# A change to a kernel

A Trainium2 kernel in Tile for eight cores. Each change is traced through the code before it is run; then its result is given, and at the end why.

## The inputs

From the reference program:

~~~python
kernel_name = 'mk_seq_postln_d1_jaxref_r8_7a7bdb'
~~~

The reference program's inputs, by name, type and shape, before any split over the cores:

~~~text
L0_attn_x: bfloat16 [4, 1024, 128]
L0_attn_time_decay: bfloat16 [128]
L0_attn_time_first: bfloat16 [128]
L0_attn_time_mix_k: bfloat16 [1, 1, 128]
L0_attn_time_mix_v: bfloat16 [1, 1, 128]
L0_attn_time_mix_r: bfloat16 [1, 1, 128]
L0_attn_W_key: bfloat16 [128, 128]
L0_attn_W_value: bfloat16 [128, 128]
L0_attn_W_receptance: bfloat16 [128, 128]
L0_attn_W_output: bfloat16 [128, 128]
L0_ffn_centroids: bfloat16 [8, 128]
L0_ffn_routing_bias: bfloat16 [8]
L0_ffn_Wfc_r: bfloat16 [8, 512, 128]
L0_ffn_Wproj_r: bfloat16 [8, 128, 512]
L0_ffn_Wfc_sh: bfloat16 [2, 512, 128]
L0_ffn_Wproj_sh: bfloat16 [2, 128, 512]
~~~

## The kernel

This version passes the check below.

~~~python
import concourse.bass as bass
import concourse.tile as tile
from concourse import mybir
BF = mybir.dt.bfloat16
F32 = mybir.dt.float32
I32 = mybir.dt.int32
ALU = mybir.AluOpType
ACT = mybir.ActivationFunctionType
ENG = mybir.EngineType
ALL8 = ("core_a", "core_b", "hbm")
GROUPS = [list(range(8))]
T = 512
NG = 4
C = 128
NC = T // C
RCLAMP = 40.0
def input_shard_spec():
    return {
        "L0_attn_x": (("core_a", "core_b"), None, None),
        "L0_ffn_Wfc_r": (ALL8, None, None),
        "L0_ffn_Wproj_r": (ALL8, None, None),
        "L0_ffn_Wfc_sh": (None, ALL8, None),
        "L0_ffn_Wproj_sh": (None, None, ALL8),
    }
def kernel(tc, ins, outs):
    nc = tc.nc
    V, S, P_, G = nc.vector, nc.scalar, nc.tensor, nc.gpsimd
    out = outs[0]
    x = ins["L0_attn_x"]
    def vec(n):
        t = ins["L0_attn_" + n]
        v = t[0, 0, :] if len(t.shape) == 3 else t[:]
        return v.rearrange("(p o) -> p o", o=1)
    with (
        tc.sbuf_pool(name="const", bufs=1) as cp,
        tc.sbuf_pool(name="work", bufs=1) as wp,
        tc.sbuf_pool(name="hbuf", bufs=4) as hb_pool,
        tc.sbuf_pool(name="small", bufs=2) as sp,
        tc.psum_pool(name="pup", bufs=3) as pu,
        tc.psum_pool(name="pone", bufs=5) as po,
        tc.manual_schedule(engines={ENG.PE, ENG.DVE, ENG.Activation, ENG.Pool, ENG.SP}),
    ):
        def const(shape, dt, name):
            return cp.tile(shape, dt, name=name)
        def one(shape, dt, name):
            return po.tile(shape, dt, name=name, tag="one")
        def upt(shape, dt, name):
            return pu.tile(shape, dt, name=name, tag="up")
        x0 = const([128, NG, 128], BF, "x0")
        x1h = const([128, NG, 128], BF, "x1h")
        wraw = const([128, 4, 128], BF, "wraw")
        vecs = {n: const([128, 1], BF, n) for n in ("time_decay", "time_first", "time_mix_k", "time_mix_v", "time_mix_r")}
        pidt = const([128, 1], I32, "pidt")
        fraw = const([128, 5, 128], BF, "fraw")
        praw = const([128, 5, 128], BF, "praw")
        craw = const([8, 128], BF, "craw")
        biasb = const([128, 8], BF, "biasb")
        ident = const([128, 128], BF, "ident")
        identf = const([128, 128], F32, "identf")
        ramp = const([128, T], F32, "ramp")
        epsb = const([128, 1], F32, "epsb")
        mhalf = const([128, 1], F32, "mhalf")
        S.dma_start(out=x0[:], in_=x[0, 0:T, :].rearrange("(p g) c -> p g c", g=NG))
        nc.sync.dma_start(out=wraw[:, 0, :], in_=ins["L0_attn_W_key"][:, :])
        nc.sync.dma_start(out=vecs["time_decay"][:], in_=vec("time_decay"))
        nc.sync.dma_start(out=vecs["time_mix_k"][:], in_=vec("time_mix_k"))
        S.dma_start(out=x1h[:], in_=x[0, T : 2 * T, :].rearrange("(p g) c -> p g c", g=NG))
        S.preload_act_table_set("natural_log_exp_and_others")
        G.memset(ident[:], 0.0)
        G.affine_select(
            out=ident[:], in_=ident[:], compare_op=ALU.not_equal, fill=1.0, base=0,
            pattern=[[-1, 128]], channel_multiplier=1,
        )
        G.dma_start(out=pidt[:], in_=nc.partition_id_tensor[:, :].partition_broadcast(128))
        G.iota(ramp[:], [[-1, T]], base=T - 1, channel_multiplier=0, allow_small_or_imprecise_dtypes=True)
        G.dma_start(out=fraw[:, 0:4, :], in_=ins["L0_ffn_Wfc_r"][0].rearrange("(k p) d -> p k d", p=128))
        G.dma_start(out=fraw[:, 4, :], in_=ins["L0_ffn_Wfc_sh"][:, :, :].rearrange("n f d -> (n f) d"))
        G.dma_start(
            out=praw[:, 4, :].rearrange("d (n f) -> d n f", n=2),
            in_=ins["L0_ffn_Wproj_sh"][:, :, :].rearrange("n d f -> d n f"),
        )
        nc.sync.dma_start(out=wraw[:, 1, :], in_=ins["L0_attn_W_value"][:, :])
        nc.sync.dma_start(out=vecs["time_mix_v"][:], in_=vec("time_mix_v"))
        nc.sync.dma_start(out=vecs["time_first"][:], in_=vec("time_first"))
        nc.sync.dma_start(out=praw[:, 0:4, :], in_=ins["L0_ffn_Wproj_r"][0].rearrange("d (k f) -> d k f", k=4))
        nc.sync.dma_start(out=wraw[:, 2, :], in_=ins["L0_attn_W_receptance"][:, :])
        nc.sync.dma_start(out=vecs["time_mix_r"][:], in_=vec("time_mix_r"))
        nc.sync.dma_start(out=wraw[:, 3, :], in_=ins["L0_attn_W_output"][:, :])
        G.dma_start(out=craw[:], in_=ins["L0_ffn_centroids"][:, :])
        G.dma_start(
            out=biasb[:], in_=ins["L0_ffn_routing_bias"][:].rearrange("(o e) -> o e", o=1).partition_broadcast(128)
        )
        xpT = const([128, T + 1], BF, "xpT")
        xoT = const([128, T + 1], BF, "xoT")
        dz = const([128, T], BF, "dz")
        V.memset(dz[:], 0.0)
        V.memset(xpT[:, 0:1], 0.0)
        V.memset(epsb[:], 1e-5)
        V.memset(mhalf[:], -0.5)
        spin = upt([128, T], F32, "spin")
        def warm(n):
            for _ in range(n):
                P_.matmul(spin[:], dz[:, 0:128], dz[:], start=True, stop=True)
        G.memset(identf[:], 0.0)
        G.affine_select(
            out=identf[:], in_=identf[:], compare_op=ALU.not_equal, fill=1.0, base=0,
            pattern=[[-1, 128]], channel_multiplier=1,
        )
        mixf = {n: const([128, 2], F32, "mixf" + n) for n in "kvr"}
        def mix(n, eng):
            eng.tensor_copy(mixf[n][:, 0:1], vecs["time_mix_" + n][:])
            eng.tensor_scalar(mixf[n][:, 1:2], vecs["time_mix_" + n][:], -1.0, 1.0, op0=ALU.mult, op1=ALU.add)
        w1 = {n: const([128, 128], BF, "w1" + n) for n in "kvr"}
        w2 = {n: const([128, 128], BF, "w2" + n) for n in "kvr"}
        wo = const([128, 128], BF, "wo")
        def wtrans(i, name):
            tp = one([128, 128], BF, "tpw" + name)
            P_.transpose(tp[:], wraw[:, i, :], ident[:])
            return tp
        def wscale(n, tp, eng):
            for w, i in ((w1, 0), (w2, 1)):
                if eng is V:
                    V.tensor_scalar(w[n][:], tp[:], mixf[n][:, i : i + 1], None, op0=ALU.mult)
                else:
                    S.activation(w[n][:], tp[:], ACT.Copy, scale=mixf[n][:, i : i + 1])
        def proj(n, src, name):
            ps = one([128, T], F32, name)
            P_.matmul(ps[:], w1[n][:], src[:, 1 : T + 1], start=True, stop=False)
            P_.matmul(ps[:], w2[n][:], src[:, 0:T], start=False, stop=True)
            return ps
        def untok(dst, tp):
            S.copy(dst[:, 1:].rearrange("c (p g) -> c p g", g=NG), tp[:].rearrange("c (g p) -> c p g", g=NG))
        f = const([128, 1], F32, "f")
        nf = const([128, 1], F32, "nf")
        ob = const([128, 1], F32, "ob")
        fi = const([128, 1], I32, "fi")
        i0 = const([128, 128], BF, "i0")
        i1 = const([128, 128], BF, "i1")
        wcol = const([128, 1], F32, "wcol")
        rampw = const([128, T], F32, "rampw")
        warm(6)
        tpx = upt([128, T], BF, "tpx")
        for g in range(NG):
            P_.transpose(tpx[:, g * 128 : (g + 1) * 128], x0[:, g, :], ident[:])
        tpk = wtrans(0, "k")
        S.activation(wcol[:], vecs["time_decay"][:], ACT.Exp)
        untok(xpT, tpx)
        V.tensor_scalar(fi[:], pidt[:], 1, None, op0=ALU.bitwise_and)
        V.tensor_copy(f[:], fi[:])
        V.tensor_scalar(wcol[:], wcol[:], -1.0, None, op0=ALU.mult)
        V.tensor_scalar(i1[:], ident[:], f[:], None, op0=ALU.mult)
        V.tensor_tensor(i0[:], ident[:], i1[:], op=ALU.subtract)
        mix("k", V)
        wscale("k", tpk, V)
        V.tensor_scalar(nf[:], f[:], -1.0, None, op0=ALU.mult)
        V.tensor_scalar(ob[:], f[:], -1.0, 1e38, op0=ALU.add, op1=ALU.mult)
        V.tensor_scalar(xoT[:, 0:1], xpT[:, T : T + 1], f[:], None, op0=ALU.mult)
        S.activation(rampw[:], ramp[:], ACT.Identity, scale=wcol[:])
        txo = upt([128, T], F32, "txo")
        for g in range(NG):
            P_.matmul(txo[:, g * 128 : (g + 1) * 128], x0[:, g, :], i0[:], start=True, stop=False)
            P_.matmul(txo[:, g * 128 : (g + 1) * 128], x1h[:, g, :], i1[:], start=False, stop=True)
        untok(xoT, txo)
        kp = proj("k", xpT, "kp")
        tpv = wtrans(1, "v")
        tpr = wtrans(2, "r")
        mix("v", G)
        wscale("v", tpv, V)
        zn = wp.tile([128, T], F32, name="zn")
        noend = const([128, 1], F32, "noend")
        O = wp.tile([128, T + 1], F32, name="O")
        V.tensor_tensor_reduce(
            out=zn[:], in0=kp[:], in1=rampw[:], scale=-1.0, scalar=3e38, op0=ALU.add, op1=ALU.min, accum_out=noend[:]
        )
        V.tensor_scalar(O[:, 0:1], noend[:], nf[:], ob[:], op0=ALU.mult, op1=ALU.add)
        ez = wp.tile([128, T], F32, name="ez")
        qe = const([128, 1], F32, "qe")
        pe = const([128, 1], F32, "pe")
        S.activation(ez[:], zn[:], ACT.Exp, scale=-1.0, bias=noend[:], accum_out=qe[:])
        k = proj("k", xoT, "k")
        mix("r", G)
        wscale("r", tpr, S)
        wmine = const([128, 10, 128], BF, "wmine")
        wsh = const([128, 8, 2, 128], BF, "wsh")
        wrf = const([128, 8, 4, 128], BF, "wrf")
        wrp = const([128, 8, 4, 128], BF, "wrp")
        tpf = upt([128, 5, 128], BF, "tpf")
        for i in range(5):
            P_.transpose(tpf[:, i, :], fraw[:, (i + 4) % 5, :], ident[:])
        tpq = upt([128, 5, 128], BF, "tpq")
        for i in range(5):
            P_.transpose(tpq[:, i, :], praw[:, (i + 4) % 5, :], ident[:])
        vp = proj("v", xpT, "vp")
        v = proj("v", xoT, "v")
        r = proj("r", xoT, "r")
        S.copy(wmine[:, 0, :], tpf[:, 0, :])
        S.copy(wmine[:, 1, :], tpq[:, 0, :])
        S.copy(wmine[:, 2:6, :], tpf[:, 1:5, :])
        S.activation(wmine[:, 6:10, :], tpq[:, 1:5, :], ACT.Copy, scale=0.5)
        with tc.collective(replica_groups=GROUPS, shared_outs=[wsh[:], wrf[:], wrp[:]], sems=3) as cc:
            incs = []
            for s_, (dst, lo, hi) in zip(cc.sems, ((wsh, 0, 2), (wrf, 2, 6), (wrp, 6, 10))):
                incs.append(cc.remote_dma_broadcast_einops(
                    dst[:].rearrange("p r k f -> p r (k f)"),
                    wmine[:, lo:hi, :].rearrange("p k f -> p (k f)"),
                    remote_sem=s_, repeat="R p f -> S p R f",
                ))
            for s_, inc, dst in zip(cc.sems, incs, (wsh, wrf, wrp)):
                cc.wait_inc(s_, inc, acquire=[dst[:]])
        uw = const([128, 1], F32, "uw")
        rlim = const([128, 1], F32, "rlim")
        d = wp.tile([128, T], F32, name="d")
        dpos = wp.tile([128, T], F32, name="dpos")
        dneg = wp.tile([128, T], F32, name="dneg")
        dlim = wp.tile([128, T], F32, name="dlim")
        A2 = wp.tile([128, T], F32, name="A2")
        B2 = wp.tile([128, T], BF, name="B2")
        R = wp.tile([128, T], BF, name="R")
        Q = wp.tile([128, T + 1], F32, name="Q")
        P = wp.tile([128, T + 1], F32, name="P")
        vs = wp.tile([128, T], BF, name="vs")
        er = wp.tile([128, T], F32, name="er")
        Bv = wp.tile([128, T], BF, name="Bv")
        num = wp.tile([128, T], F32, name="num")
        den = wp.tile([128, T], F32, name="den")
        lnd = wp.tile([128, T], F32, name="lnd")
        rec = wp.tile([128, T], F32, name="rec")
        rw = wp.tile([128, T], BF, name="rw")
        V.tensor_add(uw[:], vecs["time_first"][:], wcol[:])
        V.tensor_scalar(rlim[:], uw[:], -1.0, RCLAMP, op0=ALU.mult, op1=ALU.add)
        def stab(lo, hi):
            stab1(lo, hi)
            stab2(lo, hi)
        def stab1(lo, hi):
            s, s1 = slice(lo, hi), slice(lo + 1, hi + 1)
            V.tensor_tensor_scan(
                O[:, s1], wcol[:].to_broadcast([128, hi - lo]), k[:, s], O[:, lo : lo + 1], op0=ALU.add, op1=ALU.max
            )
        def stab2(lo, hi):
            s = slice(lo, hi)
            V.scalar_tensor_tensor(d[:, s], O[:, s], wcol[:], k[:, s], op0=ALU.add, op1=ALU.subtract, reverse1=True)
            V.tensor_scalar(dneg[:, s], d[:, s], 0.0, None, op0=ALU.min)
            V.tensor_scalar(dpos[:, s], d[:, s], 0.0, None, op0=ALU.max)
            V.tensor_scalar(dlim[:, s], d[:, s], rlim[:], None, op0=ALU.min)
            S.activation(B2[:, s], dneg[:, s], ACT.Exp)
            S.activation(A2[:, s], dpos[:, s], ACT.Exp, scale=-1.0)
            S.activation(R[:, s], dlim[:, s], ACT.Exp, bias=uw[:])
        def wkvp(lo, hi):
            s = slice(lo, hi)
            G.tensor_mul(Bv[:, s], B2[:, s], vs[:, s])
            G.tensor_mul(num[:, s], R[:, s], vs[:, s])
        def wkv1(c, act):
            s, s1, c0 = slice(c * C, (c + 1) * C), slice(c * C + 1, (c + 1) * C + 1), slice(c * C, c * C + 1)
            V.tensor_tensor_scan(Q[:, s1], A2[:, s], B2[:, s], Q[:, c0], op0=ALU.mult, op1=ALU.add)
            V.tensor_tensor_scan(P[:, s1], A2[:, s], Bv[:, s], P[:, c0], op0=ALU.mult, op1=ALU.add)
            V.tensor_add(den[:, s], R[:, s], Q[:, s])
            (V if act else G).tensor_add(num[:, s], num[:, s], P[:, s])
            if act:
                G.tensor_mul(num[:, s], num[:, s], sr0[:])
            else:
                V.scalar_tensor_tensor(den[:, s], er[:, s], 1.0, den[:, s], op0=ALU.add, op1=ALU.mult)
        def wkv2(c, act):
            s = slice(c * C, (c + 1) * C)
            if act:
                S.activation(lnd[:, s], den[:, s], ACT.Ln)
                S.activation(rec[:, s], lnd[:, s], ACT.Exp, scale=-1.0)
            else:
                V.reciprocal(rec[:, s], den[:, s])
        def wkv3(c):
            s = slice(c * C, (c + 1) * C)
            V.tensor_mul(rw[:, s], num[:, s], rec[:, s])
        S.copy(vs[:], v[:])
        S.activation(er[:], r[:], ACT.Exp, scale=-1.0)
        stab(0, C)
        ep0 = wp.tile([128, C], F32, name="ep0")
        sr0 = wp.tile([128, C], F32, name="sr0")
        V.tensor_scalar(ep0[:], er[:, 0:C], 1e18, 1.0, op0=ALU.min, op1=ALU.add)
        S.activation(ep0[:], ep0[:], ACT.Ln)
        S.activation(sr0[:], ep0[:], ACT.Exp, scale=-1.0)
        zj = wp.tile([128, T], F32, name="zj")
        V.scalar_tensor_tensor(zj[:], ez[:], 1.0, vp[:], op0=ALU.mult, op1=ALU.mult, accum_out=pe[:])
        V.tensor_scalar(Q[:, 0:1], qe[:], f[:], None, op0=ALU.mult)
        V.tensor_scalar(P[:, 0:1], pe[:], f[:], None, op0=ALU.mult)
        tpo = wtrans(3, "o")
        cps = one([128, 8], BF, "cps")
        P_.transpose(cps[:], craw[:], ident[0:8, 0:8])
        centT = const([128, 8], F32, "centT")
        wkvp(0, C)
        wkv1(0, True)
        S.copy(wo[:], tpo[:])
        S.copy(centT[:], cps[:])
        wkv2(0, True)
        stab1(C, T)
        wkv3(0)
        warm(8)
        biasf = const([128, 8], F32, "biasf")
        V.tensor_copy(biasf[:], biasb[:])
        gath = const([128, NC, 8, 128], BF, "gath")
        x1 = [const([128, 128], F32, f"x1_{c}") for c in range(NC)]
        x1T = [const([128, 128], BF, f"x1T_{c}") for c in range(NC)]
        x1Tf = [const([128, 128], F32, f"x1Tf_{c}") for c in range(NC)]
        acc = [const([128, 128], F32, f"acc_{c}") for c in range(NC)]
        cws = [const([128, 8], F32, f"cw_{c}") for c in range(NC)]
        outt = [const([128, 128], BF, f"outt_{c}") for c in range(NC)]
        def ln_mv(tag):
            return sp.tile([128, 2], F32, name="mv" + tag, tag="mv")
        def ln_stats(src, mv, tag):
            st = sp.tile([128, 6], F32, name="st" + tag, tag="st")
            V.bn_stats(st[:], src)
            V.bn_aggr(mv[:], st[:])
        def ln_rstd(mv, tag, act):
            rs = sp.tile([128, 2], F32, name="rs" + tag, tag="rs")
            if act:
                S.activation(rs[:, 0:1], mv[:, 1:2], ACT.Ln, bias=epsb[:])
                S.activation(rs[:, 1:2], rs[:, 0:1], ACT.Exp, scale=-0.5)
            else:
                V.tensor_scalar(rs[:, 0:1], mv[:, 1:2], 1e-5, None, op0=ALU.add)
                G.tensor_tensor(rs[:, 1:2], rs[:, 0:1], mhalf[:], op=ALU.pow)
            return rs
        def ln_norm(dst, src, mv, rs):
            V.tensor_scalar(dst, src, mv[:, 0:1], rs[:, 1:2], op0=ALU.subtract, op1=ALU.mult)
        live = {}
        def pre0(c):
            zp = one([128, 128], F32, f"zp{c}")
            P_.matmul(zp[:], xoT[:, 1 + c * C : 1 + (c + 1) * C], ident[:], start=True, stop=False)
            P_.matmul(zp[:], rw[:, c * C : (c + 1) * C], wo[:], start=False, stop=True)
            return zp, ln_mv(f"a{c}")
        def pre1(c):
            zp, mv = pre0(c)
            ln_stats(zp[:], mv, f"a{c}")
            rs = ln_rstd(mv, f"a{c}", False)
            live["pre", c] = (zp, mv, rs)
        def pre2(c, between=None):
            zp, mv, rs = live.pop(("pre", c))
            ln_norm(x1[c][:], zp[:], mv, rs)
            if between:
                between()
            xtp = one([128, 128], F32, f"xtp{c}")
            P_.transpose(xtp[:], x1[c][:], identf[:])
            V.tensor_copy(x1T[c][:], xtp[:])
            V.tensor_copy(x1Tf[c][:], xtp[:])
        def route1(c):
            rp = one([128, 8], F32, f"rp{c}")
            P_.matmul(rp[:], x1Tf[c][:], centT[:], start=True, stop=True)
            th = sp.tile([128, 8], F32, name=f"th{c}", tag="th")
            S.activation(th[:], rp[:], ACT.Tanh, scale=0.5)
            bal = sp.tile([128, 8], F32, name=f"bal{c}", tag="bal")
            V.tensor_tensor(bal[:], rp[:], biasf[:], op=ALU.add)
            m8 = sp.tile([128, 8], F32, name=f"m8{c}", tag="m8")
            V.max(m8[:], bal[:])
            sel = sp.tile([128, 8], F32, name=f"sel{c}", tag="sel")
            V.tensor_scalar(sel[:], bal[:], m8[:, 1:2], None, op0=ALU.is_ge)
            sth = sp.tile([128, 8], F32, name=f"sth{c}", tag="sth")
            ts = sp.tile([128, 1], F32, name=f"ts{c}", tag="ts")
            V.tensor_tensor_reduce(
                out=sth[:], in0=sel[:], in1=th[:], scale=-0.25, scalar=0.0, op0=ALU.mult, op1=ALU.add, accum_out=ts[:]
            )
            live["route", c] = (th, sel, ts)
        def route2(c):
            th, sel, ts = live.pop(("route", c))
            t2 = sp.tile([128, 8], F32, name=f"t2{c}", tag="t2")
            S.activation(t2[:], th[:], ACT.Tanh, scale=0.5, bias=ts[:])
            V.scalar_tensor_tensor(cws[c][:], t2[:], 1.0, sel[:], op0=ALU.add, op1=ALU.mult)
        units = [(c, u) for c in range(NC) for u in range(10)]
        def up(i):
            c, u = units[i]
            ps = upt([128, 4, C], F32, "up")
            for q in range(4):
                w = wsh[:, u * 4 + q, 0, :] if u < 2 else wrf[:, u - 2, q, :]
                P_.matmul(ps[:, q, :], w, x1T[c][:], start=True, stop=True)
            live["ps", i] = ps
        def gelu(i):
            hb = hb_pool.tile([128, 4, C], BF, name="hb", tag="hb")
            S.activation(hb[:], live.pop(("ps", i))[:], ACT.Gelu)
            live["hb", i] = hb
        def groups(c):
            return [(0, 4), (4, 2), (6, 1), (7, 1)] if c == NC - 1 else [(0, 4), (4, 4)]
        def down(i):
            c, u = units[i]
            hb = live.pop(("hb", i))
            if u < 2:
                if u == 0:
                    live["accp"] = one([128, 128], F32, f"accp{c}")
                accp = live["accp"]
                for q in range(4):
                    P_.matmul(accp[:], hb[:, q, :], wsh[:, u * 4 + q, 1, :], start=(u == 0 and q == 0), stop=(u == 1 and q == 3))
                if u == 1:
                    V.scalar_tensor_tensor(acc[c][:], x1[c][:], 2.0, accp[:], op0=ALU.mult, op1=ALU.add)
                return
            e = u - 2
            for e0, n in groups(c):
                if e0 <= e < e0 + n:
                    break
            if e == e0:
                live["pd"] = one([128, n, 128], F32, "pd")
            pd = live["pd"]
            for q in range(4):
                P_.matmul(pd[:, e - e0, :], hb[:, q, :], wrp[:, e, q, :], start=(q == 0), stop=(q == 3))
            if e != e0 + n - 1:
                return
            if n == 1:
                V.scalar_tensor_tensor(
                    acc[c][:], pd[:, 0, :], cws[c][:, e : e + 1], acc[c][:], op0=ALU.mult, op1=ALU.add
                )
                return
            prod = hb_pool.tile([128, 4, 128], F32, name="prod", tag="prod")
            V.tensor_tensor(
                prod[:, 0:n, :], pd[:], cws[c][:, e0 : e0 + n].unsqueeze(2).to_broadcast([128, n, 128]), op=ALU.mult
            )
            if n == 4:
                G.tensor_add(prod[:, 0:2, :], prod[:, 0:2, :], prod[:, 2:4, :])
            G.tensor_add(prod[:, 0, :], prod[:, 0, :], prod[:, 1, :])
            G.tensor_add(acc[c][:], acc[c][:], prod[:, 0, :])
        def fin1(c):
            mv = ln_mv(f"b{c}")
            ln_stats(acc[c][:], mv, f"b{c}")
            rs = ln_rstd(mv, f"b{c}", False)
            live["fin", c] = (mv, rs)
        def fin2(c):
            mv, rs = live.pop(("fin", c))
            ln_norm(outt[c][:], acc[c][:], mv, rs)
            with tc.collective(replica_groups=GROUPS, shared_outs=[gath[:, c]], sems=1) as cc:
                (rs_,) = cc.sems
                inc = cc.remote_dma_broadcast_einops(gath[:, c], outt[c][:], remote_sem=rs_, repeat="R p f -> S p R f")
                cc.wait_inc(rs_, inc, acquire=[gath[:, c]])
            o4 = out[:, :, :].rearrange("b (s c p) d -> c p (b s) d", p=C, s=2)
            nc.sync.dma_start(out=o4[c], in_=gath[:, c])
        s_ = slice(C, T)
        zp, mv = pre0(0)
        V.scalar_tensor_tensor(d[:, s_], O[:, s_], wcol[:], k[:, s_], op0=ALU.add, op1=ALU.subtract, reverse1=True)
        ln_stats(zp[:], mv, "a0")
        rs = ln_rstd(mv, "a0", True)
        live["pre", 0] = (zp, mv, rs)
        warm(6)
        V.tensor_scalar(dneg[:, s_], d[:, s_], 0.0, None, op0=ALU.min)
        V.tensor_scalar(dpos[:, s_], d[:, s_], 0.0, None, op0=ALU.max)
        S.activation(B2[:, s_], dneg[:, s_], ACT.Exp)
        S.activation(A2[:, s_], dpos[:, s_], ACT.Exp, scale=-1.0)
        pre2(0, lambda: V.tensor_scalar(dlim[:, s_], d[:, s_], rlim[:], None, op0=ALU.min))
        S.activation(R[:, s_], dlim[:, s_], ACT.Exp, bias=uw[:])
        S.preload_act_table_set("gelu_and_others")
        wkvp(C, 2 * C)
        wkvp(2 * C, T)
        up(0)
        up(1)
        wkv1(1, False)
        wkv2(1, False)
        wkv3(1)
        for i in range(len(units)):
            c, u = units[i]
            last = c == NC - 1
            gelu(i)
            if u == 1:
                route2(c)
            if i + 2 < len(units):
                up(i + 2)
            down(i)
            if u == 0:
                route1(c)
            if not last:
                if u == (3 if c == 0 else 1):
                    pre1(c + 1)
                if u == (5 if c == 0 else 3):
                    pre2(c + 1)
                if u == 6 and c + 2 < NC:
                    wkv1(c + 2, False)
                    wkv2(c + 2, False)
                    wkv3(c + 2)
            if u == 2 and c > 0:
                fin1(c - 1)
            if u == 4 and c > 0:
                fin2(c - 1)
        fin1(NC - 1)
        fin2(NC - 1)
~~~

## The check

Each version is built for the chip and then run in the instruction-level simulator with its race detector on. The run must end, and the outputs must be finite and agree with the reference within bounds. A version can fail by a data race, a semaphore race, a deadlock, NaN or inf, wrong values, a read of memory that it has not written, or a refusal by the build. The simulator fills memory that was never written with NaN and refuses most reads of bytes that still belong to an earlier tile. Tile gives a tile its slot at its first write; tiles of one tag take their slots in the order in which the code first writes them, while other ready work may be reordered; a deadlock over slots is found when the kernel is built.

## Change 1, to the kernel above

~~~diff
--- before.py
+++ after.py
@@ -59,6 +59,7 @@
         identf = const([128, 128], F32, "identf")
         ramp = const([128, T], F32, "ramp")
         epsb = const([128, 1], F32, "epsb")
+        oneb = const([128, 1], F32, "oneb")
         mhalf = const([128, 1], F32, "mhalf")
         S.dma_start(out=x0[:], in_=x[0, 0:T, :].rearrange("(p g) c -> p g c", g=NG))
         nc.sync.dma_start(out=wraw[:, 0, :], in_=ins["L0_attn_W_key"][:, :])
@@ -96,6 +97,7 @@
         V.memset(dz[:], 0.0)
         V.memset(xpT[:, 0:1], 0.0)
         V.memset(epsb[:], 1e-5)
+        V.memset(oneb[:], 1.0)
         V.memset(mhalf[:], -0.5)
         spin = upt([128, T], F32, "spin")
         def warm(n):
@@ -138,7 +140,7 @@
         i1 = const([128, 128], BF, "i1")
         wcol = const([128, 1], F32, "wcol")
         rampw = const([128, T], F32, "rampw")
-        warm(6)
+        warm(5)
         tpx = upt([128, T], BF, "tpx")
         for g in range(NG):
             P_.transpose(tpx[:, g * 128 : (g + 1) * 128], x0[:, g, :], ident[:])
@@ -147,9 +149,9 @@
         untok(xpT, tpx)
         V.tensor_scalar(fi[:], pidt[:], 1, None, op0=ALU.bitwise_and)
         V.tensor_copy(f[:], fi[:])
-        V.tensor_scalar(wcol[:], wcol[:], -1.0, None, op0=ALU.mult)
         V.tensor_scalar(i1[:], ident[:], f[:], None, op0=ALU.mult)
         V.tensor_tensor(i0[:], ident[:], i1[:], op=ALU.subtract)
+        V.tensor_scalar(wcol[:], wcol[:], -1.0, None, op0=ALU.mult)
         mix("k", V)
         wscale("k", tpk, V)
         V.tensor_scalar(nf[:], f[:], -1.0, None, op0=ALU.mult)
@@ -164,8 +166,13 @@
         kp = proj("k", xpT, "kp")
         tpv = wtrans(1, "v")
         tpr = wtrans(2, "r")
+        k = proj("k", xoT, "k")
         mix("v", G)
-        wscale("v", tpv, V)
+        mix("r", G)
+        wrT = const([128, 128], BF, "wrT")
+        S.copy(wrT[:], tpr[:])
+        G.tensor_scalar(w1["r"][:], wrT[:], mixf["r"][:, 0:1], None, op0=ALU.mult)
+        G.tensor_scalar(w2["r"][:], wrT[:], mixf["r"][:, 1:2], None, op0=ALU.mult)
         zn = wp.tile([128, T], F32, name="zn")
         noend = const([128, 1], F32, "noend")
         O = wp.tile([128, T + 1], F32, name="O")
@@ -176,10 +183,6 @@
         ez = wp.tile([128, T], F32, name="ez")
         qe = const([128, 1], F32, "qe")
         pe = const([128, 1], F32, "pe")
-        S.activation(ez[:], zn[:], ACT.Exp, scale=-1.0, bias=noend[:], accum_out=qe[:])
-        k = proj("k", xoT, "k")
-        mix("r", G)
-        wscale("r", tpr, S)
         wmine = const([128, 10, 128], BF, "wmine")
         wsh = const([128, 8, 2, 128], BF, "wsh")
         wrf = const([128, 8, 4, 128], BF, "wrf")
@@ -190,12 +193,10 @@
         tpq = upt([128, 5, 128], BF, "tpq")
         for i in range(5):
             P_.transpose(tpq[:, i, :], praw[:, (i + 4) % 5, :], ident[:])
-        vp = proj("v", xpT, "vp")
-        v = proj("v", xoT, "v")
-        r = proj("r", xoT, "r")
         S.copy(wmine[:, 0, :], tpf[:, 0, :])
+        S.copy(wmine[:, 2:6, :], tpf[:, 1:5, :])
+        S.activation(ez[:], zn[:], ACT.Exp, scale=-1.0, bias=noend[:], accum_out=qe[:])
         S.copy(wmine[:, 1, :], tpq[:, 0, :])
-        S.copy(wmine[:, 2:6, :], tpf[:, 1:5, :])
         S.activation(wmine[:, 6:10, :], tpq[:, 1:5, :], ACT.Copy, scale=0.5)
         with tc.collective(replica_groups=GROUPS, shared_outs=[wsh[:], wrf[:], wrp[:]], sems=3) as cc:
             incs = []
@@ -227,6 +228,10 @@
         rec = wp.tile([128, T], F32, name="rec")
         rw = wp.tile([128, T], BF, name="rw")
         V.tensor_add(uw[:], vecs["time_first"][:], wcol[:])
+        wscale("v", tpv, V)
+        v = proj("v", xoT, "v")
+        vp = proj("v", xpT, "vp")
+        r = proj("r", xoT, "r")
         V.tensor_scalar(rlim[:], uw[:], -1.0, RCLAMP, op0=ALU.mult, op1=ALU.add)
         def stab(lo, hi):
             stab1(lo, hi)
@@ -269,18 +274,19 @@
         def wkv3(c):
             s = slice(c * C, (c + 1) * C)
             V.tensor_mul(rw[:, s], num[:, s], rec[:, s])
-        S.copy(vs[:], v[:])
-        S.activation(er[:], r[:], ACT.Exp, scale=-1.0)
+        sA, sB = slice(0, C), slice(C, T)
+        S.copy(vs[:, sA], v[:, sA])
         stab(0, C)
-        ep0 = wp.tile([128, C], F32, name="ep0")
-        sr0 = wp.tile([128, C], F32, name="sr0")
-        V.tensor_scalar(ep0[:], er[:, 0:C], 1e18, 1.0, op0=ALU.min, op1=ALU.add)
-        S.activation(ep0[:], ep0[:], ACT.Ln)
-        S.activation(sr0[:], ep0[:], ACT.Exp, scale=-1.0)
         zj = wp.tile([128, T], F32, name="zj")
         V.scalar_tensor_tensor(zj[:], ez[:], 1.0, vp[:], op0=ALU.mult, op1=ALU.mult, accum_out=pe[:])
         V.tensor_scalar(Q[:, 0:1], qe[:], f[:], None, op0=ALU.mult)
         V.tensor_scalar(P[:, 0:1], pe[:], f[:], None, op0=ALU.mult)
+        r0 = wp.tile([128, C], F32, name="r0")
+        sr0 = wp.tile([128, C], F32, name="sr0")
+        V.tensor_scalar(r0[:], r[:, sA], -41.0, None, op0=ALU.max)
+        S.activation(r0[:], r0[:], ACT.Exp, scale=-1.0)
+        S.activation(r0[:], r0[:], ACT.Ln, bias=oneb[:])
+        S.activation(sr0[:], r0[:], ACT.Exp, scale=-1.0)
         tpo = wtrans(3, "o")
         cps = one([128, 8], BF, "cps")
         P_.transpose(cps[:], craw[:], ident[0:8, 0:8])
@@ -292,7 +298,9 @@
         wkv2(0, True)
         stab1(C, T)
         wkv3(0)
-        warm(8)
+        S.activation(er[:, sB], r[:, sB], ACT.Exp, scale=-1.0)
+        S.copy(vs[:, sB], v[:, sB])
+        warm(12)
         biasf = const([128, 8], F32, "biasf")
         V.tensor_copy(biasf[:], biasb[:])
         gath = const([128, NC, 8, 128], BF, "gath")
@@ -325,27 +333,33 @@
             P_.matmul(zp[:], xoT[:, 1 + c * C : 1 + (c + 1) * C], ident[:], start=True, stop=False)
             P_.matmul(zp[:], rw[:, c * C : (c + 1) * C], wo[:], start=False, stop=True)
             return zp, ln_mv(f"a{c}")
-        def pre1(c):
-            zp, mv = pre0(c)
+        def pre_a(c):
+            live["pre", c] = pre0(c)
+        def pre_b(c):
+            zp, mv = live["pre", c]
             ln_stats(zp[:], mv, f"a{c}")
-            rs = ln_rstd(mv, f"a{c}", False)
-            live["pre", c] = (zp, mv, rs)
-        def pre2(c, between=None):
+            live["pre", c] = (zp, mv, ln_rstd(mv, f"a{c}", c == 0))
+        def pre_c(c):
             zp, mv, rs = live.pop(("pre", c))
             ln_norm(x1[c][:], zp[:], mv, rs)
-            if between:
-                between()
+        def pre_d(c):
             xtp = one([128, 128], F32, f"xtp{c}")
             P_.transpose(xtp[:], x1[c][:], identf[:])
+            live["xtp", c] = xtp
+        def pre_e(c):
+            xtp = live.pop(("xtp", c))
             V.tensor_copy(x1T[c][:], xtp[:])
             V.tensor_copy(x1Tf[c][:], xtp[:])
-        def route1(c):
+        def route_a(c):
             rp = one([128, 8], F32, f"rp{c}")
             P_.matmul(rp[:], x1Tf[c][:], centT[:], start=True, stop=True)
+            live["rp", c] = rp
+        def route_b(c):
+            rp = live.pop(("rp", c))
             th = sp.tile([128, 8], F32, name=f"th{c}", tag="th")
-            S.activation(th[:], rp[:], ACT.Tanh, scale=0.5)
             bal = sp.tile([128, 8], F32, name=f"bal{c}", tag="bal")
             V.tensor_tensor(bal[:], rp[:], biasf[:], op=ALU.add)
+            S.activation(th[:], rp[:], ACT.Tanh, scale=0.5)
             m8 = sp.tile([128, 8], F32, name=f"m8{c}", tag="m8")
             V.max(m8[:], bal[:])
             sel = sp.tile([128, 8], F32, name=f"sel{c}", tag="sel")
@@ -356,11 +370,14 @@
                 out=sth[:], in0=sel[:], in1=th[:], scale=-0.25, scalar=0.0, op0=ALU.mult, op1=ALU.add, accum_out=ts[:]
             )
             live["route", c] = (th, sel, ts)
-        def route2(c):
-            th, sel, ts = live.pop(("route", c))
+        def route_c(c):
+            th, sel, ts = live["route", c]
             t2 = sp.tile([128, 8], F32, name=f"t2{c}", tag="t2")
             S.activation(t2[:], th[:], ACT.Tanh, scale=0.5, bias=ts[:])
-            V.scalar_tensor_tensor(cws[c][:], t2[:], 1.0, sel[:], op0=ALU.add, op1=ALU.mult)
+            live["t2", c] = t2
+        def route_d(c):
+            th, sel, ts = live.pop(("route", c))
+            V.scalar_tensor_tensor(cws[c][:], live.pop(("t2", c))[:], 1.0, sel[:], op0=ALU.add, op1=ALU.mult)
         units = [(c, u) for c in range(NC) for u in range(10)]
         def up(i):
             c, u = units[i]
@@ -373,8 +390,10 @@
             hb = hb_pool.tile([128, 4, C], BF, name="hb", tag="hb")
             S.activation(hb[:], live.pop(("ps", i))[:], ACT.Gelu)
             live["hb", i] = hb
+        def accinit(c):
+            V.scalar_tensor_tensor(acc[c][:], x1[c][:], 2.0, live["accp"][:], op0=ALU.mult, op1=ALU.add)
         def groups(c):
-            return [(0, 4), (4, 2), (6, 1), (7, 1)] if c == NC - 1 else [(0, 4), (4, 4)]
+            return [(e, 1) for e in range(8)] if c == NC - 1 else [(0, 4), (4, 4)]
         def down(i):
             c, u = units[i]
             hb = live.pop(("hb", i))
@@ -384,8 +403,6 @@
                 accp = live["accp"]
                 for q in range(4):
                     P_.matmul(accp[:], hb[:, q, :], wsh[:, u * 4 + q, 1, :], start=(u == 0 and q == 0), stop=(u == 1 and q == 3))
-                if u == 1:
-                    V.scalar_tensor_tensor(acc[c][:], x1[c][:], 2.0, accp[:], op0=ALU.mult, op1=ALU.add)
                 return
             e = u - 2
             for e0, n in groups(c):
@@ -403,12 +420,14 @@
                     acc[c][:], pd[:, 0, :], cws[c][:, e : e + 1], acc[c][:], op0=ALU.mult, op1=ALU.add
                 )
                 return
+            live["pd", c, e0] = pd
+        def combine(c, e0):
+            pd = live.pop(("pd", c, e0))
             prod = hb_pool.tile([128, 4, 128], F32, name="prod", tag="prod")
             V.tensor_tensor(
-                prod[:, 0:n, :], pd[:], cws[c][:, e0 : e0 + n].unsqueeze(2).to_broadcast([128, n, 128]), op=ALU.mult
+                prod[:], pd[:], cws[c][:, e0 : e0 + 4].unsqueeze(2).to_broadcast([128, 4, 128]), op=ALU.mult
             )
-            if n == 4:
-                G.tensor_add(prod[:, 0:2, :], prod[:, 0:2, :], prod[:, 2:4, :])
+            G.tensor_add(prod[:, 0:2, :], prod[:, 0:2, :], prod[:, 2:4, :])
             G.tensor_add(prod[:, 0, :], prod[:, 0, :], prod[:, 1, :])
             G.tensor_add(acc[c][:], acc[c][:], prod[:, 0, :])
         def fin1(c):
@@ -425,50 +444,93 @@
                 cc.wait_inc(rs_, inc, acquire=[gath[:, c]])
             o4 = out[:, :, :].rearrange("b (s c p) d -> c p (b s) d", p=C, s=2)
             nc.sync.dma_start(out=o4[c], in_=gath[:, c])
-        s_ = slice(C, T)
-        zp, mv = pre0(0)
-        V.scalar_tensor_tensor(d[:, s_], O[:, s_], wcol[:], k[:, s_], op0=ALU.add, op1=ALU.subtract, reverse1=True)
-        ln_stats(zp[:], mv, "a0")
-        rs = ln_rstd(mv, "a0", True)
-        live["pre", 0] = (zp, mv, rs)
-        warm(6)
-        V.tensor_scalar(dneg[:, s_], d[:, s_], 0.0, None, op0=ALU.min)
-        V.tensor_scalar(dpos[:, s_], d[:, s_], 0.0, None, op0=ALU.max)
-        S.activation(B2[:, s_], dneg[:, s_], ACT.Exp)
-        S.activation(A2[:, s_], dpos[:, s_], ACT.Exp, scale=-1.0)
-        pre2(0, lambda: V.tensor_scalar(dlim[:, s_], d[:, s_], rlim[:], None, op0=ALU.min))
-        S.activation(R[:, s_], dlim[:, s_], ACT.Exp, bias=uw[:])
+        pre_a(0)
+        V.scalar_tensor_tensor(d[:, sB], O[:, sB], wcol[:], k[:, sB], op0=ALU.add, op1=ALU.subtract, reverse1=True)
+        pre_b(0)
+        warm(7)
+        V.tensor_scalar(dneg[:, sB], d[:, sB], 0.0, None, op0=ALU.min)
+        V.tensor_scalar(dpos[:, sB], d[:, sB], 0.0, None, op0=ALU.max)
+        S.activation(B2[:, sB], dneg[:, sB], ACT.Exp)
+        S.activation(A2[:, sB], dpos[:, sB], ACT.Exp, scale=-1.0)
+        pre_c(0)
+        pre_d(0)
+        V.tensor_scalar(dlim[:, sB], d[:, sB], rlim[:], None, op0=ALU.min)
+        pre_e(0)
+        S.activation(R[:, sB], dlim[:, sB], ACT.Exp, bias=uw[:])
         S.preload_act_table_set("gelu_and_others")
-        wkvp(C, 2 * C)
-        wkvp(2 * C, T)
+        for c in range(1, NC):
+            wkvp(c * C, (c + 1) * C)
         up(0)
         up(1)
+        route_a(0)
         wkv1(1, False)
-        wkv2(1, False)
-        wkv3(1)
+        def hooks(c, u):
+            nxt, wk, prv = c + 1, c + 2, c - 1
+            if c == 0:
+                if u == 0:
+                    wkv2(1, False)
+                    route_b(0)
+                    wkv3(1)
+                if u == 1:
+                    accinit(0)
+                    pre_a(1)
+                if u == 2:
+                    pre_b(1)
+                    route_c(0)
+                if u == 3:
+                    route_d(0)
+                    pre_c(1)
+                if u == 4:
+                    pre_d(1)
+                if u == 5:
+                    pre_e(1)
+                    wkv1(2, False)
+                    combine(0, 0)
+                if u == 6:
+                    wkv2(2, False)
+                    wkv3(2)
+                if u == 8:
+                    route_a(1)
+                return
+            if u == 0:
+                if nxt < NC:
+                    pre_a(nxt)
+                combine(prv, 4)
+                route_b(c)
+            if u == 1:
+                if nxt < NC:
+                    pre_b(nxt)
+                accinit(c)
+            if u == 2:
+                route_c(c)
+                if wk < NC:
+                    wkv1(wk, False)
+            if u == 3:
+                route_d(c)
+                if nxt < NC:
+                    pre_c(nxt)
+            if u == 4:
+                if nxt < NC:
+                    pre_d(nxt)
+                fin1(prv)
+            if u == 5:
+                if nxt < NC:
+                    pre_e(nxt)
+                if c < NC - 1:
+                    combine(c, 0)
+            if u == 6:
+                fin2(prv)
+                if wk < NC:
+                    wkv2(wk, False)
+                    wkv3(wk)
+            if u == 8 and nxt < NC:
+                route_a(nxt)
         for i in range(len(units)):
             c, u = units[i]
-            last = c == NC - 1
             gelu(i)
-            if u == 1:
-                route2(c)
             if i + 2 < len(units):
                 up(i + 2)
             down(i)
-            if u == 0:
-                route1(c)
-            if not last:
-                if u == (3 if c == 0 else 1):
-                    pre1(c + 1)
-                if u == (5 if c == 0 else 3):
-                    pre2(c + 1)
-                if u == 6 and c + 2 < NC:
-                    wkv1(c + 2, False)
-                    wkv2(c + 2, False)
-                    wkv3(c + 2)
-            if u == 2 and c > 0:
-                fin1(c - 1)
-            if u == 4 and c > 0:
-                fin2(c - 1)
+            hooks(c, u)
         fin1(NC - 1)
         fin2(NC - 1)
~~~

### Trace

1. The hunks, in diff order.
 - `oneb`: new const F32 [128,1], memset on V.
 - `warm(6)` becomes `warm(5)` on `spin`. The `wcol` negation moves below `i1`/`i0` on V.
 - `k = proj(...)` moves ahead of `mix`. `wscale("r", tpr, S)` becomes `S.copy(wrT)` plus two `G.tensor_scalar`. `wscale("v")` moves later.
 - The `ez` Exp moves between the `wmine` copies on S. `v`, `vp` and `r` move after the collective (tag `one`, 5 PSUM slots).
 - `vs` and `er` are split into `sA` and `sB`; `ep0` becomes `r0` with a clamp at -41.
 - `warm(8)` becomes `warm(12)`.
 - `pre1/pre2` become `pre_a..pre_e`; `route1/route2` become `route_a..route_d`.
 - `accinit` and `combine` leave `down`. `groups(3)` becomes eight groups of one.
 - The loop tail becomes `hooks(c, u)`, called after `down(i)`.

2. New operands. `wrT` is an SBUF BF tile written by `S.copy(wrT[:], tpr[:])`; G reads `wrT` and `mixf["r"]`, both SBUF, so the Trainium skill's bar on GpSimd touching PSUM is respected. `mixf["r"]` comes from `mix("r", G)` two lines earlier. `oneb` is written by V long before `S.activation(r0[:], r0[:], ACT.Ln, bias=oneb[:])`. Closed.

3. Does the `wcol` move break a reader? The readers are `rampw` on S (written later in the code), `uw` and the scans. The negation still precedes each of them. Closed.

4. Does tag `one` jam in the preamble? First writes on PE run: `tpk`, `kp`, `tpv`, `tpr`, `k`, which fill five slots. `v` then takes the slot of `tpk`, freed by `wscale("k")`. `vp` takes that of `kp`, freed by the `zn` reduction, which comes before `wscale("v")` on V. `r` and `tpo` take those of `tpv` and `tpr`, freed by V and by `S.copy(wrT)`. Live are now `k`, `v`, `vp`, `r`, `tpo`. `cps` needs `vp`, freed by `zj` on V; `zj` waits for `ez` and `vp`, neither later than `cps` on PE. `zp0` takes `tpo`'s slot after `S.copy(wo)`, and `xtp0` that of `cps` after `S.copy(centT)`. No cycle appears.

5. Does S hold anything that PE needs in the new order? `ez` waits for `zn`, which needs `kp` and `rampw`; both are earlier. `wmine[:, 1, :]` waits for `tpq`, whose `up` slot is freed by `untok(xoT, txo)`, earlier on S. `up` has `spin`, `tpx`, `txo` in three slots; `tpf` takes that of `tpx`, and `tpq` that of `txo`. `up(0)` and `up(1)` take those of `tpf` and `tpq`, `up(2)` that of `spin` after `warm(7)`. Closed.

6. Are the split halves complete? `wkvp(0, C)` reads `vs[:, sA]`, written before. `wkvp(C..)` reads `vs[:, sB]`, copied before it. `er[:, sA]` is now unwritten; its readers are `wkv1(c, False)` for c = 1, 2, 3, all in `sB`. The clamp gives at most exp(41), about 6.4e17, near the old 1e18, and Ln(1 + x) replaces the separate add. Values are the same in substance.

7. First trips of `hooks`, c = 0.
 - u = 0: `route_b(0)` reads `rp0`; `wkv2(1)` and `wkv3(1)` write `rw` chunk 1.
 - u = 1: `accinit(0)` reads `accp` completed by `down(1)`; `pre_a(1)` reads `rw` chunk 1.
 - u = 3: `route_d(0)` writes `cws[0]`.
 - u = 5: `combine(0, 0)` pops `("pd", 0, 0)`, set by `down` at e = 3, and reads `cws[0]`, written at u = 3. 
 `up(10)` at i = 8 needs `x1T[1]`, written at u = 5. All ordered.

8. Middle trip, c = 1, u = 0. Live in `one`: `pd(0,4)`, `rp1`, `accp1`, `zp2`, four of five. `combine(0, 4)` and `route_b(1)` then free two. At u = 2 `pd(1,0)` is written with `zp2` still live and `accp1` freed by `accinit(1)`. `fin1(0)` at u = 4 follows `combine(0, 4)` in code order. `rw` chunk 3 is written at u = 6 before `pre_a(3)` at c = 2, u = 0. The `mv` tag alternates: `pre_b` at u = 1, `pre_c` at u = 3, `fin1` at u = 4, `fin2` at u = 6, within two slots. No fault.

9. Last trip, c = 3, with `[(e, 1) for e in range(8)]`. Is `cws[3]` ready? The loop body is `gelu(i)`, `up(i + 2)`, `down(i)`, `hooks(c, u)`. At u = 2, `down(32)` has e = 0, e0 = 0, n = 1, so `e == e0 + n - 1` and it issues at once
 `V.scalar_tensor_tensor(acc[c][:], pd[:, 0, :], cws[c][:, e : e + 1], acc[c][:], ...)`
 with c = 3, reading `cws[3][:, 0:1]`. Who writes `cws[3]`? Only `route_d(3)`: `V.scalar_tensor_tensor(cws[c][:], live.pop(("t2", c))[:], ...)`. In `hooks`, `if u == 3: route_d(c)`, and that runs after `down(33)`.
 So the read at u = 2, and the second at u = 3 (e = 1, column 1), both precede the write in code order.

10. Could something else supply those bytes or reorder the read? `cws` is `[const([128, 8], F32, f"cw_{c}") ...]`: four separate tiles with their own names, and no memset touches them. DVE is in the `manual_schedule` set, and both instructions sit on V. Dependencies are tracked in code order, so the read can only become a reader before the later write, never a waiter on it. `t2` for c = 3 is not even computed until `route_c(3)` in the hooks of u = 2. In the version before, group `(0, 4)` read `cws[3]` at u = 5 and `route2(3)` ran at u = 1, so the order held; the split into groups of one moved the first read from u = 5 to u = 2 while the write moved from u = 1 to u = 3.

11. Remaining places at c = 3: `acc[3]` is initialised by `accinit(3)` at u = 1, before the first add. `combine(2, 4)` at u = 0 finds its key. `fin1(2)` at u = 4 and `fin2(2)` at u = 6 follow. `pre_*`, `route_a` and `wkv` are guarded by `nxt < NC` and `wk < NC`. Nothing more.

12. Weighing: no slot cycle or operand fault was found. The read of `cws[3]` columns 0 and 1 before any write to that tile is certain on every schedule. It is expected to surface as a read of unwritten memory, either as a tile with no slot yet or as the NaN fill; NaN in the last chunk would be only the consequence.

Verdict before the run: it reads memory that it has not written, or goes out of bounds (chance of passing: 3 in 100).

### Result

The version read memory that it had not written, or went out of bounds.

~~~text
concourse.bass_interp.WorkerFailure: Worker process crashed during simulation: 1 (exit code 1), 2 (exit code 1), 3 (exit code 1), 4 (exit code 1), 5 (exit code 1), 6 (exit code 1), 7 (exit code 1), 8 (exit code 1)
Worker 1 raised RuntimeError: Attempt to read data for sbuf tensor cw_3_386 (id: 101) accessed memory that's uninitialized
(The other workers' errors are in this exception's `raised`, and on stderr.)
~~~

## Trying a fix

Steps 9 and 10 already found this fault: the tensor `cw_3_386` in the message is the tile `cws[3]`, which `down(32)` and `down(33)` read before `route_d(3)` writes it. A repair must put `route_c(c)` and `route_d(c)` in the hooks of u = 1 at the latest.

~~~diff
--- before.py
+++ after.py
@@ -502,10 +502,10 @@
                     pre_b(nxt)
                 accinit(c)
+                route_c(c)
+                route_d(c)
             if u == 2:
-                route_c(c)
                 if wk < NC:
                     wkv1(wk, False)
             if u == 3:
-                route_d(c)
                 if nxt < NC:
                     pre_c(nxt)
~~~

With both calls at u = 1, `cws[3]` is complete in code order before `down(32)`, and the eight single groups stay. `route_b(c)` at u = 0 supplies `th`, `sel` and `ts`. The Tanh on S waits only for the earlier `ts` on V, and `route_d` waits only for that Tanh, so no cycle arises. Tile counts are unchanged. The remaining risk is a slot, race or value fault that the early crash hid; none was found. Chance of passing: 88 in 100.

The patched version passed the check.

The run confirms the cure in the build and the simulator; no chip ran it. The two calls also move up for chunks 1 and 2, whose first `cws` reads come at u = 5, more than the fault needed; their place at u = 2 and 3 is given up. "A repair must put `route_c(c)` and `route_d(c)`" at u = 1 is false: postponing the single-group adds past `route_d(3)` would also order them.

## Why change 1 failed

The rule, that a read such as this one of `cws[3]` on V may not meet memory which nothing has written, comes from the message and the stated check. Before the change, `route2(3)` wrote the tile at u = 1 and group `(0, 4)` read it at u = 5. A chip would go wrong too: the weights of experts 0 and 1 would be whatever SBUF held, and would reach the last output chunk through `acc[3]`.

The trace in hindsight. The forecast was right. Step 9 decided it, by running `down(32)` against the hook at u = 3, and step 10 compares the order before the change correctly.

Two small slips do not touch the finding. Step 2 says "two lines earlier"; `mix("r", G)` stands three lines above the first `G.tensor_scalar`. Step 3 says "The readers are `rampw` on S (written later in the code), `uw` and the scans"; both `d` computations also read `wcol`, still after the negation.

The particular slot reuse in steps 4 and 5, such as `up(2)` taking that of `spin`, is a guess about the allocator. The patched version keeps that preamble, so its pass settles the doubts over a deadlock there, for the build and the simulator only.

To carry over. When a change makes the first read of a tile earlier (here by splitting a group) or its write later, or both, run the loop for each chunk that it touches and compare the trip of the first read with the trip of the write, including the order of calls inside one trip.
